# A change to a kernel

A Trainium2 kernel in Tile for eight cores. Each change is traced through the code before it is run; then its result is given, and at the end why.

## The inputs

From the reference program:

~~~python
kernel_name = 'mk_flamingo_gated_d1_seqx_r8_5dbd93'
~~~

The reference program's inputs, by name, type and shape, before any split over the cores:

~~~text
x: bfloat16 [8, 128, 256]
ctx_2048: bfloat16 [8, 128, 256]
g_xattn: bfloat16 [1]
g_ffn: bfloat16 [1]
L0_xattn_ssm_kernel: bfloat16 [16, 256]
L0_xattn_D: bfloat16 [16]
L0_ffn_w_norm: bfloat16 [256]
L0_ffn_w_router: bfloat16 [256, 32]
L0_ffn_w_gate: bfloat16 [32, 256, 176]
L0_ffn_w_up: bfloat16 [32, 256, 176]
L0_ffn_w_down: bfloat16 [32, 176, 256]
L0_ffn_sw_gate: bfloat16 [256, 704]
L0_ffn_sw_up: bfloat16 [256, 704]
L0_ffn_sw_down: bfloat16 [704, 256]
L0_ffn_w_shared_gate: bfloat16 [256, 1]
~~~

## The kernel

This version passes the check below.

~~~python
import numpy as np
import ml_dtypes
import concourse.bass as bass
from concourse import mybir
from concourse.libnrt import (
    PhysicalAddress,
    get_dma_mask_from_physical,
    logical_to_physical_core_id,
)
ACT = mybir.ActivationFunctionType
ALU = mybir.AluOpType
BF = mybir.dt.bfloat16
F32 = mybir.dt.float32
ALL8 = ("core_a", "core_b", "hbm")
NCORE = 8
P = 128
FR = mybir.dt.float32r
POOL = mybir.EngineType.Pool
SP = mybir.EngineType.SP
ACTE = mybir.EngineType.Activation
GROUP4 = ("core_b", "hbm")
def input_shard_spec():
    return {
        "x": (None, ALL8, None),
        "ctx_2048": (None, ALL8, None),
        "L0_xattn_ssm_kernel": (ALL8, None),
        "L0_xattn_D": (ALL8,),
        "L0_ffn_w_gate": (GROUP4, None, None),
        "L0_ffn_w_up": (GROUP4, None, None),
        "L0_ffn_w_down": (GROUP4, None, None),
    }
def _order_tables():
    b = np.arange(P) // 16
    r = np.arange(P) % 16
    before_b = b[:, None] < b[None, :]
    same_b = b[:, None] == b[None, :]
    before_r = r[:, None] < r[None, :]
    t = np.stack([before_b | (same_b & before_r), before_b | same_b, before_b], axis=1)
    return t.astype(np.float32).astype(ml_dtypes.bfloat16)
def kernel(tc, ins, outs):
    nc = tc.nc
    order_t = nc.inline_tensor(_order_tables(), name="order_tab")
    with (
        tc.sbuf_pool(name="sb", bufs=1) as sb,
        tc.psum_pool(name="ps", bufs=1) as ps,
        tc.tile_pool(name="dr", bufs=1, space=bass.MemoryType.DRAM) as dr,
    ):
        _body(tc, nc, ins, outs[0], sb, ps, order_t, dr)
def _arms(tc, engines):
    for arm in tc.SwitchCoreId(engines, n=128):
        chip = arm.logical - arm.logical % NCORE
        yield arm, arm.logical % NCORE, chip
def _to(arm, chip, rank):
    dst = logical_to_physical_core_id(chip + rank, arm.node_id_4)
    pa = PhysicalAddress.from_phys(dst)
    return pa, get_dma_mask_from_physical(arm.pa.phys, dst)
def _body(tc, nc, ins, out, sb, ps, order_t, dr):
    def S(shape, dt, name):
        return sb.tile(shape, dt, name=name)
    def bank(shape, dt=F32):
        return ps.tile(shape, dt, tag="bank", bufs=6, name="bank")
    def acc(shape, dt=F32):
        return ps.tile(shape, dt, tag="acc", bufs=2, name="acc")
    xin = S([P, 3, 2, P], BF, "xin")
    gm_all = S([P, NCORE, 64], BF, "gm_all")
    part_in = S([P, 3, 256], BF, "part_in")
    fin_dr = dr.tile([8, P, 256], BF, name="fin_dr")
    with tc.collective(
        replica_groups=[list(range(NCORE))],
        shared_outs=[xin[:], gm_all[:], part_in[:], fin_dr[:]],
        sems=4,
    ) as cc, tc.manual_schedule():
        _compute(tc, nc, ins, out, S, bank, acc, order_t, cc, xin, gm_all, part_in, fin_dr)
def _compute(tc, nc, ins, out, S, bank, acc, order_t, cc, xin, gm_all, part_in, fin_dr):
    s_x, s_g, s_p, s_f = cc.sems
    ksb = S([1, 2, P], BF, "ksb")
    d_sb = S([1, 2], BF, "d_sb")
    kpad = S([1, 2, 256], F32, "kpad")
    ctx_sb = S([P, 256], BF, "ctx_sb")
    x_sb = S([P, 256], BF, "x_sb")
    ta_bf = S([P, 2, P], BF, "ta_bf")
    ta = S([P, 2, P], FR, "ta")
    tb = S([P, 2, P], F32, "tb")
    ident = S([P, P], BF, "ident")
    identr = S([P, P], FR, "identr")
    ident32 = S([P, P], F32, "ident32")
    flip = S([P, P], BF, "flip")
    mhalf = S([P, 1], F32, "mhalf")
    warm = S([P, 512], BF, "warm")
    gts = S([P, 2], BF, "gts")
    tg = S([P, 2], F32, "tg")
    wn = S([P, 2], BF, "wn")
    wn32 = S([P, 2], F32, "wn32")
    wr = S([P, 2, 32], BF, "wr")
    wsg = S([P, 2, 1], BF, "wsg")
    rw = S([P, 2, 34], FR, "rw")
    order_sb = S([P, 3, P], BF, "order_sb")
    swg = S([P, 2, 704], BF, "swg")
    swu = S([P, 2, 704], BF, "swu")
    swd = S([P, 6, 256], BF, "swd")
    wg = S([P, 2, 8 * 176], BF, "wg")
    wu = S([P, 2, 8 * 176], BF, "wu")
    wd = S([P, 11, 256], BF, "wd")
    xT = S([P, 2, P], BF, "xT")
    xTr = S([P, 2, P], FR, "xTr")
    gm = S([P, 64], BF, "gm")
    part_out = S([P, 3, 256], BF, "part_out")
    fin = S([P, 256], BF, "fin")
    ksrc = ins["L0_xattn_ssm_kernel"]
    nc.sync.dma_start(out=ksb[:], in_=ksrc[:, 0:P].rearrange("(o h) l -> o h l", o=1))
    nc.scalar.dma_start(out=d_sb[:], in_=ins["L0_xattn_D"][:].rearrange("(o h) -> o h", o=1))
    nc.sync.dma_start(out=ctx_sb[:], in_=ins["ctx_2048"][:, :, :].rearrange("b r l -> (b r) l"))
    nc.scalar.dma_start(out=x_sb[:], in_=ins["x"][:, :, :].rearrange("b r l -> (b r) l"))
    k_ap = ksrc[:, :]
    nc.sync.dma_start(
        out=ta_bf[:], in_=bass.AP(k_ap.tensor, k_ap.offset + 1, [[1, P], [256, 2], [1, P]])
    )
    dum = S([1, 2], F32, "dum")
    nc.vector.memset(dum[:], 0.0)
    nc.scalar.activation(dum[:, 0:1], dum[:, 1:2], ACT.Tanh)
    nc.vector.memset(warm[:], 0.0)
    nc.vector.memset(kpad[:, :, 0:P], 0.0)
    nc.gpsimd.memset(ident32[:], 0.0)
    nc.gpsimd.affine_select(
        out=ident32[:], in_=ident32[:], compare_op=ALU.not_equal, fill=1.0, base=0,
        pattern=[[-1, P]], channel_multiplier=1,
    )
    nc.gpsimd.tensor_copy(ident[:], ident32[:])
    nc.gpsimd.memset(flip[:], 0.0)
    nc.gpsimd.affine_select(
        out=flip[:], in_=flip[:], compare_op=ALU.not_equal, fill=1.0, base=1 - P,
        pattern=[[1, P]], channel_multiplier=1,
    )
    nc.gpsimd.tensor_copy(identr[:], ident32[:])
    nc.gpsimd.memset(mhalf[:], -0.5)
    def warm_up(n):
        wp = acc([P, 512])
        for _ in range(n):
            nc.tensor.matmul(wp[:], lhsT=warm[:, 0:P], rhs=warm[:], start=True, stop=True)
    def rsqrt(v, mul, eps, nm):
        t = S([P, 1], F32, nm + "t")
        r = S([P, 1], F32, nm + "r")
        nc.gpsimd.tensor_scalar(t[:], v, mul, eps, ALU.mult, ALU.add)
        nc.gpsimd.tensor_tensor(r[:], t[:], mhalf[:], ALU.pow)
        return r
    nc.vector.tensor_copy(kpad[:, :, P:256], ksb[:])
    nc.vector.tensor_add(kpad[:, :, P], ksb[:, :, 0], d_sb[:])
    p_ap = kpad[:]
    for h, eng in enumerate((nc.scalar, nc.sync)):
        eng.dma_start(
            out=tb[:, h],
            in_=bass.AP(p_ap.tensor, p_ap.offset + P + 256 * h, [list(p_ap.ap[0]), [-1, P], [1, P]]),
        )
    for i, n in enumerate(("g_xattn", "g_ffn")):
        nc.sync.dma_start(out=gts[:, i : i + 1], in_=ins[n][:].partition_broadcast(P))
    nc.sync.dma_start(out=wn[:], in_=ins["L0_ffn_w_norm"][:].rearrange("(p k) -> p k", k=2))
    nc.sync.dma_start(out=wr[:], in_=ins["L0_ffn_w_router"][:, :].rearrange("(p k) e -> p k e", k=2))
    nc.sync.dma_start(out=wsg[:], in_=ins["L0_ffn_w_shared_gate"][:, :].rearrange("(p k) e -> p k e", k=2))
    for w, n in ((wg, "L0_ffn_w_gate"), (wu, "L0_ffn_w_up")):
        dst = w[:].rearrange("p k (e f) -> p k e f", f=176)
        s = ins[n][:, :, :].rearrange("e (p k) f -> p k e f", k=2)
        for k in range(2):
            nc.sync.dma_start(out=dst[:, k], in_=s[:, k])
    nc.sync.dma_start(out=order_sb[:], in_=order_t[:, :, :])
    warm_up(5)
    kT = S([P, 2, P], BF, "kT")
    ktp = bank([P, 2, P], BF)
    for mc in range(2):
        nc.tensor.transpose(ktp[:, mc], ctx_sb[:, mc * P : (mc + 1) * P], ident[:])
    nc.scalar.copy(kT[:], ktp[:])
    mvq = S([P, 2], F32, "mvq")
    stq = S([P, 6], F32, "stq")
    nc.vector.bn_stats(stq[:], x_sb[:])
    nc.vector.bn_aggr(mvq[:], stq[:])
    rq = rsqrt(mvq[:, 1:2], 1.0, 1e-5, "q")
    q_sb = S([P, 256], FR, "q_sb")
    tap = bank([P, 2, P])
    nc.tensor.matmul(tap[:], lhsT=flip[:], rhs=ta_bf[:], start=True, stop=True)
    nc.scalar.copy(ta[:], tap[:])
    kv = S([P, 2, 2, 512], FR, "kv")
    def products(eng, mc, h):
        kk = kT[:, mc].rearrange("p (b h i) -> p h b i", b=8, h=2)[:, h]
        eng.tensor_tensor(
            kv[:, mc, h].rearrange("p (b i j) -> p b i j", b=8, i=8),
            kk.unsqueeze(3).broadcast_to([P, 8, 8, 8]),
            kk.unsqueeze(2).broadcast_to([P, 8, 8, 8]),
            ALU.mult,
        )
    products(nc.vector, 0, 0)
    products(nc.gpsimd, 1, 0)
    products(nc.vector, 0, 1)
    nc.vector.tensor_scalar(q_sb[:], x_sb[:], mvq[:, 0:1], rq[:], ALU.subtract, ALU.mult)
    products(nc.vector, 1, 1)
    warm_up(4)
    qtp = bank([P, 2, P])
    for lc in range(2):
        nc.tensor.matmul(qtp[:, lc], lhsT=q_sb[:, lc * P : (lc + 1) * P], rhs=identr[:], start=True, stop=True)
    qT = S([P, 2, P], F32, "qT")
    nc.scalar.copy(qT[:], qtp[:])
    nc.scalar.activation(tg[:], gts[:], ACT.Tanh)
    nc.gpsimd.tensor_copy(wn32[:], wn[:])
    nc.gpsimd.tensor_copy(rw[:, :, 0:32], wr[:])
    nc.gpsimd.tensor_copy(rw[:, :, 32:33], wsg[:])
    nc.gpsimd.tensor_copy(rw[:, :, 33:34], wsg[:])
    warm_up(1)
    tbr = tb[:].bitcast(FR)
    z = S([P, 2, 8, P], FR, "z")
    yps = {}
    for lc, h in ((0, 0), (0, 1), (1, 0), (1, 1)):
        yp = yps[lc, h] = bank([P, 512])
        if lc == 0:
            nc.tensor.matmul(yp[:], lhsT=tbr[:, h], rhs=kv[:, 0, h], start=True, stop=True)
        else:
            nc.tensor.matmul(yp[:], lhsT=ta[:, h], rhs=kv[:, 0, h], start=True, stop=False)
            nc.tensor.matmul(yp[:], lhsT=tbr[:, h], rhs=kv[:, 1, h], start=False, stop=True)
    def times_q(lc, h, i0, i1):
        nc.vector.tensor_mul(
            z[:, lc].rearrange("p i (b h j) -> p h b i j", b=8, h=2)[:, h, :, i0:i1],
            yps[lc, h][:].rearrange("p (b i j) -> p b i j", b=8, i=8)[:, :, i0:i1],
            qT[:, lc].rearrange("p (b h i) -> p h b i", b=8, h=2)[:, h, :, i0:i1]
            .unsqueeze(3).broadcast_to([P, 8, i1 - i0, 8]),
        )
    x1 = S([P, 2, P], F32, "x1")
    st1 = S([P, 2, 6], F32, "st1")
    mv1 = S([P, 2], F32, "mv1")
    def residual(lc, xa):
        nc.vector.scalar_tensor_tensor(
            x1[:, lc], xa[:], tg[:, 0:1], x_sb[:, lc * P : (lc + 1) * P], ALU.mult, ALU.add
        )
        nc.vector.bn_stats(st1[:, lc], x1[:, lc])
    def sum_i(xa, lc, i0, i1):
        for i in range(i0, i1):
            nc.tensor.matmul(xa[:], lhsT=z[:, lc, i], rhs=identr[:], start=(i == 0), stop=(i == 7))
    xa0 = acc([P, P])
    xa1 = acc([P, P])
    times_q(0, 0, 0, 8)
    times_q(0, 1, 0, 8)
    sum_i(xa0, 0, 0, 8)
    times_q(1, 0, 0, 8)
    times_q(1, 1, 0, 4)
    sum_i(xa1, 1, 0, 4)
    times_q(1, 1, 4, 8)
    residual(0, xa0)
    sum_i(xa1, 1, 4, 8)
    residual(1, xa1)
    nc.vector.bn_aggr(mv1[:], st1[:])
    rs = rsqrt(mv1[:, 1:2], 1.0 + 1e-6, 1e-11, "s")
    x1f = x1[:].rearrange("p a l -> p (a l)")
    xc = S([P, 256], FR, "xc")
    diag = S([P, P], FR, "diag")
    nc.vector.tensor_scalar(xc[:], x1f, mv1[:, 0:1], None, ALU.subtract)
    nc.vector.tensor_scalar(diag[:], ident32[:], rs[:], None, ALU.mult)
    warm_up(2)
    for k in range(2):
        xnp = bank([P, P])
        nc.tensor.matmul(xnp[:], lhsT=xc[:, k::2], rhs=diag[:], start=True, stop=True)
        if k == 0:
            nc.scalar.activation(xT[:, k], xnp[:], ACT.Copy, scale=wn32[:, k : k + 1])
            xnp0 = xnp
        else:
            nc.vector.tensor_scalar(xT[:, k], xnp[:], wn32[:, k : k + 1], None, ALU.mult)
            nc.vector.tensor_scalar(xTr[:, 0], xnp0[:], wn32[:, 0:1], None, ALU.mult)
            nc.scalar.activation(xTr[:, k], xnp[:], ACT.Copy, scale=wn32[:, k : k + 1])
    for arm, me, chip in _arms(tc, [POOL]):
        for d in (1, 2, 3):
            pa, mask = _to(arm, chip, me ^ d)
            cc.remote_dma(
                xin[:, d - 1], xT[:], remote_sem=s_x, pid=pa.pnc, routing_id=pa.rid, dma_engine_mask=mask
            )
    cc.wait_inc(s_x, 48, acquire=[xin[:]])
    h_own = S([P, 11, P], BF, "h_own")
    hs_own = S([P, 11, P], BF, "hs_own")
    hs = S([P, 11, 384], BF, "hs")
    h1 = S([P, 11, 384], BF, "h1")
    hw_own = S([P, 11, P], BF, "hw_own")
    hw = S([P, 11, 384], BF, "hw")
    wbc = S([P, 4, P], BF, "wbc")
    owns = []
    def own_mm(s0, s1):
        gp = bank([P, s1 - s0, P])
        up = bank([P, s1 - s0, P])
        for w, dst in ((wg, gp), (wu, up)):
            for s in range(s0, s1):
                for k in range(2):
                    nc.tensor.matmul(
                        dst[:, s - s0], lhsT=w[:, k, s::11], rhs=xT[:, k], start=(k == 0), stop=(k == 1)
                    )
        owns.append((s0, s1, gp, up))
    def own_act(n):
        s0, s1, gp, up = owns[n]
        nc.scalar.activation(hs_own[:, s0:s1], gp[:], ACT.Silu)
        nc.vector.tensor_mul(h_own[:, s0:s1], up[:], hs_own[:, s0:s1])
    own_mm(0, 4)
    lg = acc([P, 34])
    for k in range(2):
        nc.tensor.matmul(lg[:], lhsT=xTr[:, k], rhs=rw[:, k], start=(k == 0), stop=(k == 1))
    own_mm(4, 8)
    own_mm(8, 11)
    lgs = S([P, 33], F32, "lgs")
    nc.vector.tensor_copy(lgs[:], lg[:, 0:33])
    top = S([P, 8], F32, "top")
    nc.vector.max(top[:], lgs[:, 0:32])
    nmax = S([P, 1], F32, "nmax")
    nc.vector.tensor_scalar(nmax[:], top[:, 0:1], -1.0, None, ALU.mult)
    msk = S([P, 32], F32, "msk")
    nc.vector.tensor_scalar(msk[:], lgs[:, 0:32], top[:, 3:4], None, ALU.is_ge)
    ex = S([P, 32], F32, "ex")
    zs = S([P, 1], F32, "zs")
    nc.scalar.activation(ex[:], lgs[:, 0:32], ACT.Exp, bias=nmax[:], accum_out=zs[:])
    eg = S([P, 1], F32, "eg")
    nc.scalar.activation(eg[:], lgs[:, 32:33], ACT.Exp, scale=-1.0)
    nc.vector.tensor_copy(gm[:, 32:64], msk[:])
    rz = S([P, 1], F32, "rz")
    nc.vector.reciprocal(rz[:], zs[:])
    nc.vector.scalar_tensor_tensor(gm[:, 0:32], ex[:], rz[:], msk[:], ALU.mult, ALU.mult)
    i_g = cc.remote_dma_broadcast_einops(gm_all[:], gm[:], remote_sem=s_g, repeat="R p f -> S p R f")
    cc.wait_inc(s_g, i_g, acquire=[gm_all[:]])
    for n in range(3):
        own_act(n)
    sg_tg = S([P, 1], F32, "sg_tg")
    nc.vector.tensor_scalar(eg[:], eg[:], 1.0, None, ALU.add)
    nc.vector.reciprocal(sg_tg[:], eg[:])
    r1 = rsqrt(mv1[:, 1:2], 1.0, 1e-5, "r1")
    r1t = S([P, 1], F32, "r1t")
    nc.gpsimd.tensor_mul(r1t[:], r1[:], tg[:, 1:2])
    nc.gpsimd.tensor_mul(sg_tg[:], sg_tg[:], tg[:, 1:2])
    base = S([P, 256], F32, "base")
    nc.gpsimd.tensor_scalar(base[:], x1f, mv1[:, 0:1], r1t[:], ALU.subtract, ALU.mult)
    nc.gpsimd.tensor_add(base[:], base[:], x1f)
    def gate_up(s):
        gp = bank([P, 3, P])
        up = bank([P, 3, P])
        for w, dst in ((wg, gp), (wu, up)):
            for k in range(2):
                nc.tensor.matmul(dst[:], lhsT=w[:, k, s::11], rhs=xin[:, :, k], start=(k == 0), stop=(k == 1))
        nc.scalar.activation(hs[:, s], gp[:].rearrange("p a t -> p (a t)"), ACT.Silu)
        nc.vector.tensor_mul(h1[:, s], up[:].rearrange("p a t -> p (a t)"), hs[:, s])
    def weigh(s, eng):
        eng.tensor_mul(hw[:, s], h1[:, s], wbc[:, 1:4].rearrange("p a t -> p (a t)"))
    for s in range(3):
        gate_up(s)
    pid = nc.vector.partition_id()
    e0 = 8 * (pid % 4)
    b0 = pid % 2
    b1 = (pid // 2) % 2
    half = (pid // 4) * 4
    slots = [pid, (pid // 2) * 2 + (1 - b0), half + (2 - 2 * b1) + b0, half + (2 - 2 * b1) + (1 - b0)]
    mine = S([P, 8, 8], BF, "mine")
    nc.vector.tensor_copy(mine[:], gm_all[:, :, 32:64][:, :, bass.ds(e0, 8)])
    pos = acc([P, 8, 8])
    mms = [(0, slice(0, 8), None)]
    mms += [(1, slice(c + 1, 8), c) for c in range(7)]
    mms += [(2, slice(0, c), c) for c in range(1, 8)]
    for n, (t, cols, c) in enumerate(mms):
        rhs = mine[:] if c is None else mine[:, c : c + 1].broadcast_to([P, cols.stop - cols.start, 8])
        nc.tensor.matmul(pos[:, cols], lhsT=order_sb[:, t], rhs=rhs, start=(n == 0), stop=(n == len(mms) - 1))
    gate_up(3)
    w_exp = S([P, 4, 8, 16], BF, "w_exp")
    gmf = gm_all[:].rearrange("p c e -> p (c e)")
    posf = pos[:].rearrange("p c e -> p (c e)")
    for d, c in enumerate(slots):
        nc.vector.scalar_tensor_tensor(
            w_exp[:, d],
            posf[:, bass.ds(c * 8, 8)].unsqueeze(2).broadcast_to([P, 8, 16]),
            128.0,
            gmf[:, bass.ds(c * 64 + e0, 8)].unsqueeze(2).broadcast_to([P, 8, 16]),
            ALU.is_lt,
            ALU.mult,
        )
    gate_up(4)
    wbp = acc([P, 4, P])
    for d in range(4):
        nc.tensor.matmul(
            wbp[:, d], lhsT=w_exp[:, d].rearrange("p e f -> p (e f)"), rhs=ident[:], start=True, stop=True
        )
    nc.scalar.copy(wbc[:], wbp[:])
    nc.gpsimd.memset(swd[0:64, 5, :], 0.0)
    nc.gpsimd.tensor_copy(swg[0:1, 0, 0:1], mine[0:1, 0, 0:1])
    nc.sync.dma_start(out=swg[:], in_=ins["L0_ffn_sw_gate"][:, :].rearrange("(p k) f -> p k f", k=2))
    nc.sync.dma_start(out=swu[:], in_=ins["L0_ffn_sw_up"][:, :].rearrange("(p k) f -> p k f", k=2))
    nc.sync.dma_start(
        out=wd[:],
        in_=ins["L0_ffn_w_down"][:, :, :].rearrange("e f c -> (e f) c").rearrange("(n s) c -> n s c", s=11),
    )
    sd = ins["L0_ffn_sw_down"]
    nc.sync.dma_start(out=swd[:, 0:5, :], in_=sd[0:640, :].rearrange("(s p) c -> p s c", p=P))
    nc.sync.dma_start(out=swd[64:128, 5, :], in_=sd[640:704, :])
    for s in range(5, 11):
        gate_up(s)
        weigh(s - 5, nc.gpsimd)
        if s >= 7:
            weigh(s - 1, nc.vector)
    weigh(10, nc.vector)
    sh = S([P, 6, P], BF, "sh")
    shg = S([P, 6, P], BF, "shg")
    def shared(c0, c1):
        gp = bank([P, c1 - c0, P])
        up = bank([P, c1 - c0, P])
        for w, dst in ((swg, gp), (swu, up)):
            for c in range(c0, c1):
                f0 = min(128 * c, 576)
                for k in range(2):
                    nc.tensor.matmul(
                        dst[:, c - c0], lhsT=w[:, k, f0 : f0 + P], rhs=xT[:, k], start=(k == 0), stop=(k == 1)
                    )
        nc.scalar.activation(shg[:, c0:c1], gp[:], ACT.Silu)
        nc.vector.tensor_mul(sh[:, c0:c1], up[:], shg[:, c0:c1])
    shared(0, 4)
    for d in (1, 2, 3):
        ap = acc([P, 256])
        for s in range(11):
            nc.tensor.matmul(
                ap[:], lhsT=hw[:, s, (d - 1) * P : d * P], rhs=wd[:, s], start=(s == 0), stop=(s == 10)
            )
        nc.scalar.copy(part_out[:, d - 1], ap[:])
        for arm, me, chip in _arms(tc, [POOL]):
            pa, mask = _to(arm, chip, me ^ d)
            cc.remote_dma(
                part_in[:, d - 1], part_out[:, d - 1], remote_sem=s_p,
                pid=pa.pnc, routing_id=pa.rid, dma_engine_mask=mask,
            )
    cc.wait_inc(s_p, 48, acquire=[part_in[:]])
    nc.vector.tensor_mul(hw_own[:], h_own[:], wbc[:, 0:1].broadcast_to([P, 11, P]))
    shared(4, 6)
    shp = acc([P, 256])
    for c in range(6):
        nc.tensor.matmul(shp[:], lhsT=sh[:, c], rhs=swd[:, c], start=(c == 0), stop=(c == 5))
    nc.vector.scalar_tensor_tensor(base[:], shp[:], sg_tg[:], base[:], ALU.mult, ALU.add)
    acco = acc([P, 256])
    for s in range(11):
        nc.tensor.matmul(acco[:], lhsT=hw_own[:, s], rhs=wd[:, s], start=(s == 0), stop=False)
    for d in range(3):
        nc.tensor.matmul(acco[:], lhsT=ident[:], rhs=part_in[:, d], start=False, stop=(d == 2))
    nc.vector.scalar_tensor_tensor(fin[:], acco[:], tg[:, 1:2], base[:], ALU.mult, ALU.add)
    for arm, me, chip in _arms(tc, [POOL, SP]):
        pa, mask = _to(arm, chip, 0)
        cc.remote_dma(
            fin_dr[:, 16 * me : 16 * me + 16, :], fin[:], remote_sem=s_f,
            pid=pa.pnc, routing_id=pa.rid, dma_engine_mask=mask,
        )
        if me == 0:
            n = sum(
                get_dma_mask_from_physical(
                    logical_to_physical_core_id(chip + r, arm.node_id_4), arm.pa.phys
                ).bit_count()
                for r in range(NCORE)
            )
            cc.wait_inc(s_f, n, acquire=[fin_dr[:]])
            nc.sync.dma_start(out=out[:, :, :], in_=fin_dr[:])
~~~

## The check

Each version is built for the chip and then run in the instruction-level simulator with its race detector on. The run must end, and the outputs must be finite and agree with the reference within bounds. A version can fail by a data race, a semaphore race, a deadlock, NaN or inf, wrong values, a read of memory that it has not written, or a refusal by the build. The simulator fills memory that was never written with NaN and refuses most reads of bytes that still belong to an earlier tile. Tile gives a tile its slot at its first write; tiles of one tag take their slots in the order in which the code first writes them, while other ready work may be reordered; a deadlock over slots is found when the kernel is built.

## Change 1, to the kernel above

~~~diff
--- before.py
+++ after.py
@@ -86,6 +86,7 @@
     ident32 = S([P, P], F32, "ident32")
     flip = S([P, P], BF, "flip")
     mhalf = S([P, 1], F32, "mhalf")
+    euler = S([P, 33], F32, "euler")
     warm = S([P, 512], BF, "warm")
     gts = S([P, 2], BF, "gts")
     tg = S([P, 2], F32, "tg")
@@ -111,13 +112,25 @@
     nc.scalar.dma_start(out=d_sb[:], in_=ins["L0_xattn_D"][:].rearrange("(o h) -> o h", o=1))
     nc.sync.dma_start(out=ctx_sb[:], in_=ins["ctx_2048"][:, :, :].rearrange("b r l -> (b r) l"))
     nc.scalar.dma_start(out=x_sb[:], in_=ins["x"][:, :, :].rearrange("b r l -> (b r) l"))
+    wsrc = [
+        (w[:].rearrange("p k (e f) -> p k e f", f=176)[:, k], ins[n][:, :, :].rearrange("e (p k) f -> p k e f", k=2)[:, k])
+        for w, n in ((wg, "L0_ffn_w_gate"), (wu, "L0_ffn_w_up"))
+        for k in range(2)
+    ]
+    nc.sync.dma_start(out=wsrc[0][0][:, 0:4], in_=wsrc[0][1][:, 0:4])
     k_ap = ksrc[:, :]
     nc.sync.dma_start(
         out=ta_bf[:], in_=bass.AP(k_ap.tensor, k_ap.offset + 1, [[1, P], [256, 2], [1, P]])
     )
+    pid = nc.vector.partition_id()
+    e0 = 8 * (pid % 4)
+    b0 = pid % 2
+    b1 = (pid // 2) % 2
+    half = (pid // 4) * 4
+    slots = [pid, (pid // 2) * 2 + (1 - b0), half + (2 - 2 * b1) + b0, half + (2 - 2 * b1) + (1 - b0)]
     dum = S([1, 2], F32, "dum")
     nc.vector.memset(dum[:], 0.0)
-    nc.scalar.activation(dum[:, 0:1], dum[:, 1:2], ACT.Tanh)
+    nc.scalar.activation(dum[:, 0:1], dum[:, 1:2], ACT.Silu)
     nc.vector.memset(warm[:], 0.0)
     nc.vector.memset(kpad[:, :, 0:P], 0.0)
     nc.gpsimd.memset(ident32[:], 0.0)
@@ -133,36 +146,34 @@
     )
     nc.gpsimd.tensor_copy(identr[:], ident32[:])
     nc.gpsimd.memset(mhalf[:], -0.5)
+    nc.gpsimd.memset(euler[:], float(np.e))
     def warm_up(n):
         wp = acc([P, 512])
         for _ in range(n):
             nc.tensor.matmul(wp[:], lhsT=warm[:, 0:P], rhs=warm[:], start=True, stop=True)
-    def rsqrt(v, mul, eps, nm):
-        t = S([P, 1], F32, nm + "t")
+    def rsqrt(v, eps, nm):
         r = S([P, 1], F32, nm + "r")
-        nc.gpsimd.tensor_scalar(t[:], v, mul, eps, ALU.mult, ALU.add)
-        nc.gpsimd.tensor_tensor(r[:], t[:], mhalf[:], ALU.pow)
+        nc.gpsimd.scalar_tensor_tensor(r[:], v, eps, mhalf[:], ALU.add, ALU.pow)
         return r
     nc.vector.tensor_copy(kpad[:, :, P:256], ksb[:])
     nc.vector.tensor_add(kpad[:, :, P], ksb[:, :, 0], d_sb[:])
     p_ap = kpad[:]
-    for h, eng in enumerate((nc.scalar, nc.sync)):
-        eng.dma_start(
+    for h in range(2):
+        nc.sync.dma_start(
             out=tb[:, h],
             in_=bass.AP(p_ap.tensor, p_ap.offset + P + 256 * h, [list(p_ap.ap[0]), [-1, P], [1, P]]),
         )
+    nc.sync.dma_start(out=wsrc[0][0][:, 4:8], in_=wsrc[0][1][:, 4:8])
+    nc.sync.dma_start(out=wsrc[1][0], in_=wsrc[1][1])
     for i, n in enumerate(("g_xattn", "g_ffn")):
         nc.sync.dma_start(out=gts[:, i : i + 1], in_=ins[n][:].partition_broadcast(P))
+    nc.sync.dma_start(out=wsrc[2][0], in_=wsrc[2][1])
     nc.sync.dma_start(out=wn[:], in_=ins["L0_ffn_w_norm"][:].rearrange("(p k) -> p k", k=2))
     nc.sync.dma_start(out=wr[:], in_=ins["L0_ffn_w_router"][:, :].rearrange("(p k) e -> p k e", k=2))
     nc.sync.dma_start(out=wsg[:], in_=ins["L0_ffn_w_shared_gate"][:, :].rearrange("(p k) e -> p k e", k=2))
-    for w, n in ((wg, "L0_ffn_w_gate"), (wu, "L0_ffn_w_up")):
-        dst = w[:].rearrange("p k (e f) -> p k e f", f=176)
-        s = ins[n][:, :, :].rearrange("e (p k) f -> p k e f", k=2)
-        for k in range(2):
-            nc.sync.dma_start(out=dst[:, k], in_=s[:, k])
+    nc.sync.dma_start(out=wsrc[3][0], in_=wsrc[3][1])
     nc.sync.dma_start(out=order_sb[:], in_=order_t[:, :, :])
-    warm_up(5)
+    warm_up(6)
     kT = S([P, 2, P], BF, "kT")
     ktp = bank([P, 2, P], BF)
     for mc in range(2):
@@ -172,9 +183,10 @@
     stq = S([P, 6], F32, "stq")
     nc.vector.bn_stats(stq[:], x_sb[:])
     nc.vector.bn_aggr(mvq[:], stq[:])
-    rq = rsqrt(mvq[:, 1:2], 1.0, 1e-5, "q")
+    rq = rsqrt(mvq[:, 1:2], 1e-5, "q")
     q_sb = S([P, 256], FR, "q_sb")
     tap = bank([P, 2, P])
+    warm_up(2)
     nc.tensor.matmul(tap[:], lhsT=flip[:], rhs=ta_bf[:], start=True, stop=True)
     nc.scalar.copy(ta[:], tap[:])
     kv = S([P, 2, 2, 512], FR, "kv")
@@ -191,7 +203,7 @@
     products(nc.vector, 0, 1)
     nc.vector.tensor_scalar(q_sb[:], x_sb[:], mvq[:, 0:1], rq[:], ALU.subtract, ALU.mult)
     products(nc.vector, 1, 1)
-    warm_up(4)
+    warm_up(6)
     qtp = bank([P, 2, P])
     for lc in range(2):
         nc.tensor.matmul(qtp[:, lc], lhsT=q_sb[:, lc * P : (lc + 1) * P], rhs=identr[:], start=True, stop=True)
@@ -202,7 +214,7 @@
     nc.gpsimd.tensor_copy(rw[:, :, 0:32], wr[:])
     nc.gpsimd.tensor_copy(rw[:, :, 32:33], wsg[:])
     nc.gpsimd.tensor_copy(rw[:, :, 33:34], wsg[:])
-    warm_up(1)
+    warm_up(2)
     tbr = tb[:].bitcast(FR)
     z = S([P, 2, 8, P], FR, "z")
     yps = {}
@@ -244,13 +256,13 @@
     sum_i(xa1, 1, 4, 8)
     residual(1, xa1)
     nc.vector.bn_aggr(mv1[:], st1[:])
-    rs = rsqrt(mv1[:, 1:2], 1.0 + 1e-6, 1e-11, "s")
+    rs = rsqrt(mv1[:, 1:2], 1e-11 / (1.0 + 1e-6), "s")
     x1f = x1[:].rearrange("p a l -> p (a l)")
     xc = S([P, 256], FR, "xc")
     diag = S([P, P], FR, "diag")
     nc.vector.tensor_scalar(xc[:], x1f, mv1[:, 0:1], None, ALU.subtract)
-    nc.vector.tensor_scalar(diag[:], ident32[:], rs[:], None, ALU.mult)
-    warm_up(2)
+    nc.vector.tensor_scalar(diag[:], ident32[:], rs[:], (1.0 + 1e-6) ** -0.5, ALU.mult, ALU.mult)
+    warm_up(6)
     for k in range(2):
         xnp = bank([P, P])
         nc.tensor.matmul(xnp[:], lhsT=xc[:, k::2], rhs=diag[:], start=True, stop=True)
@@ -275,52 +287,49 @@
     hw_own = S([P, 11, P], BF, "hw_own")
     hw = S([P, 11, 384], BF, "hw")
     wbc = S([P, 4, P], BF, "wbc")
-    owns = []
-    def own_mm(s0, s1):
-        gp = bank([P, s1 - s0, P])
-        up = bank([P, s1 - s0, P])
-        for w, dst in ((wg, gp), (wu, up)):
-            for s in range(s0, s1):
-                for k in range(2):
-                    nc.tensor.matmul(
-                        dst[:, s - s0], lhsT=w[:, k, s::11], rhs=xT[:, k], start=(k == 0), stop=(k == 1)
-                    )
-        owns.append((s0, s1, gp, up))
-    def own_act(n):
-        s0, s1, gp, up = owns[n]
-        nc.scalar.activation(hs_own[:, s0:s1], gp[:], ACT.Silu)
-        nc.vector.tensor_mul(h_own[:, s0:s1], up[:], hs_own[:, s0:s1])
-    own_mm(0, 4)
+    def own_mm(w, s0, s1):
+        dst = bank([P, s1 - s0, P])
+        for s in range(s0, s1):
+            for k in range(2):
+                nc.tensor.matmul(
+                    dst[:, s - s0], lhsT=w[:, k, s::11], rhs=xT[:, k], start=(k == 0), stop=(k == 1)
+                )
+        return dst
+    cuts = ((0, 4), (4, 8), (8, 11))
+    own_g = [own_mm(wg, 0, 4)]
     lg = acc([P, 34])
     for k in range(2):
         nc.tensor.matmul(lg[:], lhsT=xTr[:, k], rhs=rw[:, k], start=(k == 0), stop=(k == 1))
-    own_mm(4, 8)
-    own_mm(8, 11)
+    own_g += [own_mm(wg, *c) for c in cuts[1:]]
+    own_u = [own_mm(wu, *c) for c in cuts]
+    for (s0, s1), gp in zip(cuts, own_g):
+        nc.scalar.activation(hs_own[:, s0:s1], gp[:], ACT.Silu)
     lgs = S([P, 33], F32, "lgs")
     nc.vector.tensor_copy(lgs[:], lg[:, 0:33])
     top = S([P, 8], F32, "top")
     nc.vector.max(top[:], lgs[:, 0:32])
-    nmax = S([P, 1], F32, "nmax")
-    nc.vector.tensor_scalar(nmax[:], top[:, 0:1], -1.0, None, ALU.mult)
+    arg = S([P, 33], F32, "arg")
+    nc.vector.tensor_scalar(arg[:, 32:33], lgs[:, 32:33], -1.0, None, ALU.mult)
+    nc.vector.tensor_scalar(arg[:, 0:32], lgs[:, 0:32], top[:, 0:1], None, ALU.subtract)
+    ex = S([P, 33], F32, "ex")
+    nc.gpsimd.tensor_tensor(ex[:], euler[:], arg[:], ALU.pow)
     msk = S([P, 32], F32, "msk")
     nc.vector.tensor_scalar(msk[:], lgs[:, 0:32], top[:, 3:4], None, ALU.is_ge)
-    ex = S([P, 32], F32, "ex")
+    nc.vector.tensor_copy(gm[:, 32:64], msk[:])
     zs = S([P, 1], F32, "zs")
-    nc.scalar.activation(ex[:], lgs[:, 0:32], ACT.Exp, bias=nmax[:], accum_out=zs[:])
-    eg = S([P, 1], F32, "eg")
-    nc.scalar.activation(eg[:], lgs[:, 32:33], ACT.Exp, scale=-1.0)
-    nc.vector.tensor_copy(gm[:, 32:64], msk[:])
+    nc.vector.reduce_sum(zs[:], ex[:, 0:32], axis=mybir.AxisListType.X)
     rz = S([P, 1], F32, "rz")
     nc.vector.reciprocal(rz[:], zs[:])
-    nc.vector.scalar_tensor_tensor(gm[:, 0:32], ex[:], rz[:], msk[:], ALU.mult, ALU.mult)
+    nc.vector.scalar_tensor_tensor(gm[:, 0:32], ex[:, 0:32], rz[:], msk[:], ALU.mult, ALU.mult)
     i_g = cc.remote_dma_broadcast_einops(gm_all[:], gm[:], remote_sem=s_g, repeat="R p f -> S p R f")
     cc.wait_inc(s_g, i_g, acquire=[gm_all[:]])
-    for n in range(3):
-        own_act(n)
+    for (s0, s1), up in zip(cuts, own_u):
+        nc.vector.tensor_mul(h_own[:, s0:s1], up[:], hs_own[:, s0:s1])
+    eg = S([P, 1], F32, "eg")
     sg_tg = S([P, 1], F32, "sg_tg")
-    nc.vector.tensor_scalar(eg[:], eg[:], 1.0, None, ALU.add)
+    nc.gpsimd.tensor_scalar(eg[:], ex[:, 32:33], 1.0, None, ALU.add)
     nc.vector.reciprocal(sg_tg[:], eg[:])
-    r1 = rsqrt(mv1[:, 1:2], 1.0, 1e-5, "r1")
+    r1 = rsqrt(mv1[:, 1:2], 1e-5, "r1")
     r1t = S([P, 1], F32, "r1t")
     nc.gpsimd.tensor_mul(r1t[:], r1[:], tg[:, 1:2])
     nc.gpsimd.tensor_mul(sg_tg[:], sg_tg[:], tg[:, 1:2])
@@ -339,12 +348,6 @@
         eng.tensor_mul(hw[:, s], h1[:, s], wbc[:, 1:4].rearrange("p a t -> p (a t)"))
     for s in range(3):
         gate_up(s)
-    pid = nc.vector.partition_id()
-    e0 = 8 * (pid % 4)
-    b0 = pid % 2
-    b1 = (pid // 2) % 2
-    half = (pid // 4) * 4
-    slots = [pid, (pid // 2) * 2 + (1 - b0), half + (2 - 2 * b1) + b0, half + (2 - 2 * b1) + (1 - b0)]
     mine = S([P, 8, 8], BF, "mine")
     nc.vector.tensor_copy(mine[:], gm_all[:, :, 32:64][:, :, bass.ds(e0, 8)])
     pos = acc([P, 8, 8])
~~~

### Trace

1. The diff in order.
- `euler` [P,33] F32 is added.
- `wsrc` lists four (destination, source) pairs. Its first half-transfer moves ahead of `ta_bf`.
- The `pid` expressions move to the top.
- The `dum` activation becomes Silu.
- `euler` is filled on gpsimd.
- `rsqrt` becomes one `scalar_tensor_tensor`, and its `t` tile goes.
- Both `tb` loads are on sync, and the weight loads are interleaved with the small loads.
- The warm-up counts become 6, 2 (new), 6, 2 and 6 (tag `acc`).
- The `rs` factor moves into `diag`.
- `own_mm` makes one `bank` tile per call: three gate tiles, then three up tiles.
- The three Silus move ahead of the router arithmetic.
- Both Exp activations become one gpsimd pow over `arg`, plus `reduce_sum`.
- `eg` is formed on gpsimd.
- No remote transfer or wait count changes.

2. Are all weight bytes still loaded? `wsrc` runs w outermost and k innermost: index 0 is wg k=0, 1 is wg k=1, 2 is wu k=0, 3 is wu k=1. Each view after `[:, k]` is [128, 8, 176]. Index 0 is loaded by `[:, 0:4]` and `[:, 4:8]`, which together cover experts 0 to 7. Indices 1, 2 and 3 are loaded whole. The destination and source have the same order p, e, f, and each row of 176 elements is contiguous. The first read is `lhsT=w[:, k, s::11]`, 128 columns from s to s+127*11 = s+1397. At s=0 it ends at 1397, at s=5 at 1402, at s=10 at 1407, all inside 1408. It spans both halves, so it must depend on two transfers. The tiles are ordinary tracked tiles, so the tile framework makes both waits. Nothing is missing.

3. `tb` loads: h=0 and h=1 both go out on `nc.sync`. Could they overtake the `kpad` writes? Both follow `tensor_copy(kpad[:, :, P:256], ksb[:])` and `tensor_add(kpad[:, :, P], ...)` in trace order, and `kpad` is a tracked source. The dependency needs a semaphore because the producer is on vector, and the framework generates it. For h=1 the access starts at P+256 and steps back to 256+128-127 = 257, inside the second 256-element row. The sync queue stalls there until vector has `ksb` and `d_sb`. `ksb` was issued earlier on sync and `d_sb` on scalar. Vector's earlier work is memsets and register operations, so no cycle forms.

4. Moved registers. `pid = nc.vector.partition_id()` is now computed before the first `_arms(tc, [POOL])` and used after it in `bass.ds(e0, 8)` and `bass.ds(c * 8, 8)`. Does the switch disturb the values? The printed switches before the last use name only POOL, while the registers are vector's. No printed line rewrites a vector register by hand. How long the builder keeps them is not printed, and the Trainium skill does not say. The ranges hold. For pid=0, slots are 0, 1, 2, 3. For pid=5, b0=1, b1=0 and half=4, so slots are 5, 4, 7, 6, matching me^d. For pid=7, b0=b1=1, giving 7, 6, 4+0+1=5, 4. The last `gmf` slice ends at 7*64+24+8 = 480, below 512.

5. Activation tables: `dum[:, 1:2]` is zeroed before the Silu. Tanh and Silu may lie in different sets. The Trainium skill's page on ScalarE says a compiler pass places the load before any activation that needs one, so the change affects timing.

6. The new `rsqrt`: `nc.gpsimd.scalar_tensor_tensor(r[:], v, eps, mhalf[:], ALU.add, ALU.pow)` gives (v+eps)^(-0.5). All operands are [P,1] F32 in SBUF, with no PSUM access. Gpsimd already ran pow with `mhalf` in a two-tensor operation. Whether gpsimd accepts this fused form is not stated by the Trainium skill, and this stays a residual doubt. `mhalf` is filled early on the same engine, and the framework tracks that dependency.

7. Does the rescaling agree? Before: (v(1+1e-6)+1e-11)^-0.5. Factoring gives (1+1e-6)^-0.5 times (v + 1e-11/(1+1e-6))^-0.5. The first factor is the second scalar in `diag`, the second is `rs`. `rs` has no other reader. `tensor_scalar` takes one pointer and one immediate, and both inputs start at partition 0. `q` and `r1` had a multiplier of 1.0, so they are unchanged.

8. Warm-ups and the `acc` tag (2 slots). Order of tiles: warm 6, 2, 6, 2, then `xa0`, `xa1`, warm 6, `lg`, `pos`, `wbp`, the three `ap`, `shp`, `acco`. The added warm-up of 2 has no reader, and only PE writes it. `xa0` and `xa1` wait for earlier warm tiles, all PE work already issued. The warm 6 waits for `residual(0, xa0)`, and `lg` waits for `residual(1, xa1)`. Both are earlier than anything that depends on `lg`. `pos` and `wbp` need the warm tile and `lg` released; `lg`'s only reader is `tensor_copy(lgs[:], lg[:, 0:33])`. No circular wait arises. Each warm matmul has `start=True` and reads zeroed `warm`.

9. The `bank` tag (6 slots). Tiles: 1 `ktp`, 2 `tap`, 3 `qtp`, 4 to 7 `yps`, 8 and 9 `xnp`, 10 to 12 `own_g`, 13 to 15 `own_u`, then `gate_up` pairs. Tile 7 needs one of 1 to 3 released, by scalar copies. When `own_u`'s last tile is written, the six live tiles are exactly the own tiles, and the older tiles' readers (`times_q`, `xT`, `xTr`) precede. `gate_up(0)` needs two slots, released by Silus on `own_g[0]` and `own_g[1]`. `gate_up(1)` can take the slots of `own_g[2]` and `own_u[0]`, the latter released by the vector multiply. That multiply waits behind the gm chain on vector. Does that chain wait on a gate-up result? Its inputs are `lg`, `xTr`, `rw` and gpsimd `ex`, so no. The largest tile is 4*128*4 = 2048 bytes, one bank.

10. Accumulation inside a bank: the gate loop does s=0 k=0 start, k=1, then s=1 k=0 start. The second start clears the bits of a group already finished, and no group stays open. For `cuts[2]`, s-s0 is 0 to 2, in shape [P,3,P]. `zip(cuts, own_g)` pairs the ranges rightly, and every strip 0 to 10 of `hs_own` and `h_own` is written.

11. The router: `arg[:, 32:33]` = -logit, and `arg[:, 0:32]` = logit - max, so every column is written before `ex = euler ** arg`. `euler` is [P,33], filled with 2.71828. The first 32 exponents are at most 0, so results lie in [0,1] with at least one 1 and the sum is at least 1. `reduce_sum` reads F32 and writes F32. The rounding of e in F32, about 3e-8 relative, times an exponent of tens gives about 1e-6, below BF rounding in `gm`. `gm` halves are `ex*rz*msk` and `msk`, as before. The shared gate is 1/(1+e^(-logit)): gpsimd writes `eg` and vector reciprocates it, with each crossing tracked.

12. Could the pow on gpsimd, now after `cc.wait_inc(s_x, 48, ...)`, close a cycle across cores? Each core issues its three `xin` transfers before that wait, and the data they send is `xT`, which uses nothing remote. Likewise the `gm` broadcast precedes the s_g wait, while `eg` follows it but feeds only `sg_tg`. The counts 48 and `i_g` are unchanged. No additional writer of `xin` or `gm_all` appears.

13. The data grows by 132 bytes per partition each for `euler` and `arg` and by 4 for `ex`, less removed tiles. That is small.

14. Weighing: no certain fault was found. The riskiest new access is the first `w[:, k, s::11]` over four separately issued transfers, closed by the `[:, 0:4]` and `[:, 4:8]` pair plus tracked dependencies. Residual risks are the fused pow on gpsimd being refused, and long-lived vector registers. The forecast is a pass.

Verdict before the run: it passes the check (chance of passing: 86 in 100).

### Result

The version was refused by the build.

~~~text
ValueError: I-201: Engine Pool is invalid for TensorScalarPtr instruction. Must be DVE. A scalar_tensor_tensor runs only on the Vector engine (DVE), and the compiler refuses the program. Use nc.vector.scalar_tensor_tensor
~~~

## Trying a fix

Step 6 raised this as a doubt and left it open; the build settles it. The build refuses I-201, a TensorScalarPtr instruction on Engine Pool, because `scalar_tensor_tensor` runs only on DVE. The change's only such call on gpsimd is inside `rsqrt`, which serves `q`, `s` and `r1`; all other printed calls are on vector. The repair tried here forms (v+eps)^(-0.5) from operations that gpsimd accepts. Gpsimd `tensor_scalar` followed by `tensor_tensor` with `ALU.pow` passed before the change, so the tile `t` returns, with the add alone. Moving the call to vector would instead rest on pow there, which no printed line uses. The three-argument `rsqrt` and the factor in `diag` stay.

~~~diff
--- before.py
+++ after.py
@@ -154,5 +154,7 @@
     def rsqrt(v, eps, nm):
         r = S([P, 1], F32, nm + "r")
-        nc.gpsimd.scalar_tensor_tensor(r[:], v, eps, mhalf[:], ALU.add, ALU.pow)
+        t = S([P, 1], F32, nm + "t")
+        nc.gpsimd.tensor_scalar(t[:], v, eps, None, ALU.add)
+        nc.gpsimd.tensor_tensor(r[:], t[:], mhalf[:], ALU.pow)
         return r
     nc.vector.tensor_copy(kpad[:, :, P:256], ksb[:])
~~~

No `scalar_tensor_tensor` is left on gpsimd, and both replacement operations have forms printed elsewhere on that engine. The three `t` tiles add 4 bytes of data per partition each, with distinct names, and no count changes. The pow of `euler` uses the accepted two-tensor form. What remains is a fault hidden by the early refusal, such as the vector registers held across the switches; that risk looks small. Chance of passing: 88 in 100.

The patched version passed the check.

The run confirms that nothing else in this version fails the check; the patched version was not run on a chip. The patch cures the fault for the check. It gives up the fused sum and power; the dropped multiplier and the factor in `diag` stay. The names of the three `t` tiles differ from one another, but the third, "r1t", is also the name of the later tile `r1t`, as it was in the kernel before the change. The add could also go on vector.

## Why change 1 failed

The engine alone decides: operand shapes, SBUF placement and the two ALU operations play no part. The rule comes from the build's message. Before the change the lines were safe because `rsqrt` made the sum with a gpsimd `tensor_scalar` and the power with a gpsimd `tensor_tensor`. All three calls issued the refused form; the message does not name which one was met, likely the first, `rq`.

On a chip. The build refuses this version, so no program exists and nothing reaches a chip.

The trace in hindsight. Step 6 reached the line, quoted it and called its acceptance on gpsimd a residual doubt. Step 14 repeated the doubt and still forecast a pass. What was leaned on was that gpsimd "already ran pow with `mhalf` in a two-tensor operation", but that is `tensor_tensor`, a different instruction. In the kernel before the change every `scalar_tensor_tensor` is on `nc.vector`: `residual`, `gm[:, 0:32]`, `w_exp`, `base` and `fin`. The gpsimd compute work there is `tensor_scalar`, `tensor_tensor`, `tensor_mul`, `tensor_add`, `affine_select`, copies and fills, and the old `rsqrt` spent two gpsimd instructions on a sum and this power. No line of that kernel had the fused form on Pool, which was a reason to rank it first, though not proof. Step 14 instead ranked the first `w[:, k, s::11]` read as the riskiest, and miscounted it as spanning four transfers: a read of `wg` at k=0 spans two, as step 2 had said, and every other such read lies in one.

Step 14's other doubt, the long-lived vector registers, stands unchanged in the patched version, so the check did not object to it.

To carry over. When a change fuses two instructions into one, or moves one to another engine, check that the exact instruction is allowed on that engine: `scalar_tensor_tensor` belongs to the Vector engine, and a legal `tensor_tensor` with the same ALU operation on gpsimd does not show otherwise.
